# A change to a kernel

A Trainium2 kernel in raw Bass. Each change is traced through the code before it is run; then its result is given, and at the end why.

## The inputs

From the reference program:

~~~python
kernel_name = 'mk_adj_ffn_d1_adj_r2_6eced2'
~~~

The reference program's inputs, by name, type and shape:

~~~text
x: float32 [2048, 512]
adj: float32 [2048, 2048]
L0_ffn_shared_w1: float32 [1024, 512]
L0_ffn_shared_w2: float32 [512, 1024]
L0_ffn_expert_w1: float32 [8, 1024, 512]
L0_ffn_expert_w2: float32 [8, 512, 1024]
L0_ffn_router_w: float32 [8, 512]
L0_ffn_ln_gamma: float32 [512]
L0_ffn_ln_beta: float32 [512]
~~~

## The kernel

This version passes the check below. Parts that the changes do not touch are left out, as marked.

~~~python
from contextlib import ExitStack
import concourse.bass as bass
from concourse import mybir
ALU = mybir.AluOpType
ACT = mybir.ActivationFunctionType
F32 = mybir.dt.float32
F16 = mybir.dt.float16
BF16 = mybir.dt.bfloat16
I32 = mybir.dt.int32
AX_X = mybir.AxisListType.X
ds = bass.ds
P = 128
N = 2048
D = 512
F = 1024
E = 8
UNITS = E + 1
NT = N // P
DB = D // P
FB = F // P
EPS = 1e-5
QMIN = 1e-5
Z_GROUPS = [(0, 8, (0, 1, 2, 3, 4, 5, 6, 7)), (8, 4, (0, 1, 2, 3)), (12, 4, (0, 1, 4, 5))]
Y_GROUPS = [(0, 6), (6, 6), (12, 4)]
G0_COLS = Z_GROUPS[0][1] * P
REST = N - G0_COLS
UNROLL = 4
A_SCALE = 256.0
U_SCALE = 16.0
CHUNK = 1024
CHUNKS = UNITS * F * D // (P * CHUNK)
ROUNDS = 4
ROUND_STEPS = 2 * NT // ROUNDS
EARLY = 6
EARLY0 = CHUNKS - ROUNDS * EARLY
MACROS = 12
STEPS = len(Y_GROUPS) * NT // MACROS
CH = CHUNKS // MACROS
KINDS = CH + 1
ROUTED_TILES = N // P + E - 1
TILES = NT + ROUTED_TILES
BASE_W = D + 1
RING = 4
AHEAD = RING - 1
PAD = N
def build(nc, x, adj, adj_t, w1, w2, router_t, gamma, beta, out):
    with ExitStack() as ctx:
        def sb(name, shape, dt):
            return ctx.enter_context(nc.sbuf_tensor(name, shape, dt))
        def sem(name):
            return ctx.enter_context(nc.semaphore(name))
        x1_dram = nc.dram_tensor("x1_scratch", [N, D], F32, kind="Internal").ap()
        h_dram = nc.dram_tensor("h_scratch", [N + P, 2 * D], F16, kind="Internal").ap()
        base_dram = nc.dram_tensor("base_scratch", [N + P, BASE_W], F32, kind="Internal").ap()
        s2_dram = nc.dram_tensor("s2_scratch", [UNITS, D], F32, kind="Internal").ap()
        region = sb("region", [P, 2 * CHUNKS * CHUNK], F16)
        w1t = region[:, 0:CHUNKS * CHUNK]
        w2t = region[:, CHUNKS * CHUNK:2 * CHUNKS * CHUNK]
        o = 0
        s_hi = region[:, o:o + NT * REST]; o += NT * REST
        s_lo = region[:, o:o + NT * REST]; o += NT * REST
        u_hi = region[:, o:o + NT * D]; o += NT * D
        u_lo = region[:, o:o + NT * D]; o += NT * D
        a_in = region[:, o:o + 4 * 2 * N].bitcast(F32).rearrange("p (b n) -> p b n", b=4); o += 8 * N
        t_in = region[:, o:o + 2 * 2 * N].bitcast(F32).rearrange("p (b n) -> p b n", b=2)
        late1 = 24 * CHUNK
        xg_r = w1t[:, late1:late1 + 12 * CHUNK].bitcast(F32).rearrange("p (t d) -> p t d", d=D)
# ... lines 68 to 77 left out
        HL = Y_GROUPS[0][1] * P
# ... lines 79 to 81 left out
        raw = work[:, 6144:6144 + 4096].bitcast(F32).rearrange("p (b n) -> p b n", b=2)
# ... lines 83 to 87 left out
        hrow = work[:, 10240:12288].rearrange("p (b n) -> p b n", b=2)
        gb = sb("gb", [P, 2, D], F32)
        xb = sb("xb", [P, 2, D], F32)
        raw_early = [raw[:, 0, :], raw[:, 1, :], xb[:, :, :].rearrange("p b d -> p (b d)")]
        hb = sb("hb", [P, 2, 2 * D], F16)
        ident = sb("ident", [P, P], F16)
        ident2 = sb("ident2", [P, P], F16)
# ... lines 95 to 115 left out
        def late(shape, dt=F32):
            n = 1
            for v in shape:
                n *= v
            words = n if dt != F16 else n // 2
            v = zf[:, taken[0]:taken[0] + words]
            taken[0] += words
            v = v.bitcast(dt) if dt != F32 else v
            return v.rearrange("p (a b) -> p a b", a=shape[0]) if len(shape) == 2 else v
# ... lines 125 to 152 left out
        bank = [ctx.enter_context(nc.psum_tensor(f"bank{i}", [P, 512], F32)) for i in range(8)]
        acc = [bank[i][:, :] for i in range(8)]
# ... lines 155 to 187 left out
        p2_step = sem("p2_step")
        raw_loaded = [sem("raw_loaded0"), sem("raw_loaded1")]
        early_loaded = [sem(f"early_loaded{i}") for i in range(3)]
# ... lines 191 to 197 left out
        x1_ok = sem("x1_ok")
        x1_stored = sem("x1_stored")
        ln_seq = sem("ln_seq")
        ln_var = sem("ln_var")
# ... lines 202 to 252 left out
        w1_c = w1.rearrange("u (c b p) d -> (u c) p b d", b=2, p=P)
        w2_c = w2.rearrange("u (c p) f -> (u c) p f", p=P)
        DEG = 3
        XOPS = 3 * UNROLL + 1
        LN_OPS = 3
        WOPS1, WOPS2 = 3, 3
        WOPS = CH * WOPS1 + WOPS2
        EARLY_OPS = EARLY * WOPS2
        EARLY_CHUNKS = ROUNDS * EARLY
        def slot_count(n, b):
            return (n - b) * 8
        def early(rnd, s):
            return EARLY * rnd + s, 2, EARLY0 + EARLY * rnd + s
        def later(m, s):
            return (EARLY_CHUNKS + KINDS * m + s,) + ((1, CH * m + s) if s < CH else (2, m))
        block = ctx.enter_context(nc.Block())
        @block.sync
        def _(sp):
            sp.dma_start(xhat[:, 0:UNROLL, :], x_t[:, 0:UNROLL, :]).then_inc(x_in[0], 16)
            def load_a(j, s, first):
                if not first:
                    sp.wait_ge(slo_ok, j - 3)
                sp.dma_start(a_in[:, s, :], adj_j[ds(j, 1), :, :].rearrange("a p n -> (a p) n")).then_inc(a_loaded[s], 16)
                if not (first and s < 2):
                    sp.wait_ge(sum_ok, j - 1)
                    sp.wait_ge(rest_ok, j - 1)
                sp.dma_start(t_in[:, s % 2, :], adjt_j[ds(j, 1), :, :].rearrange("a p n -> (a p) n")
                             ).then_inc(t_loaded[s % 2], 16)
            load_a(0, 0, True)
            def load_x(batch):
                sp.dma_start(xhat[:, ds(UNROLL * batch, UNROLL), :], x_t[:, ds(UNROLL * batch, UNROLL), :]
                             ).then_inc(x_in[1], 16)
# ... lines 285 to 295 left out
            sp.dma_start(gb[:, 0, :], gamma.rearrange("(a d) -> a d", a=1).to_broadcast([P, D])).then_inc(small_in, 16)
            sp.dma_start(gb[:, 1, :], beta.rearrange("(a d) -> a d", a=1).to_broadcast([P, D])).then_inc(small_in, 16)
            sp.dma_start(rt[:, :, :], router_t.rearrange("(b p) e -> p b e", p=P)).then_inc(small_in, 16)
            def load_early(rnd, s, first):
                q, kind, c = early(rnd, s)
                if not first:
                    sp.wait_ge(tern_ok, q - 2)
                sp.dma_start(raw_early[s % 3], w2_c[ds(c, 1), :, :].rearrange("c p f -> (c p) f")
                             ).then_inc(early_loaded[s % 3], 16)
            def load_w(chunk, b):
                q, kind, c = chunk
                sp.wait_ge(tern_ok, q - 1)
                if kind == 1:
                    sp.dma_start(raw[:, b, :].rearrange("p (a d) -> p a d", a=2),
                                 w1_c[ds(c, 1), :, :, :].rearrange("c p b d -> (c p) b d")).then_inc(raw_loaded[b], 16)
                else:
                    sp.dma_start(raw[:, b, :], w2_c[ds(c, 1), :, :].rearrange("c p f -> (c p) f")
                                 ).then_inc(raw_loaded[b], 16)
            for s in range(EARLY):
                load_early(0, s, s < 3)
            with sp.Fori(1, ROUNDS) as rnd:
                for s in range(EARLY):
                    load_early(rnd, s, False)
            def macro(g, m, first):
                c0, nc_ = Y_GROUPS[g][0] * P, Y_GROUPS[g][1] * P
                for s in range(STEPS):
                    if not (first and s < 2):
                        sp.wait_ge(atlo_ok, STEPS * m + s - 1)
                    j = STEPS * (m - g * NT // STEPS) + s
                    sp.dma_start(at[:, s % 2, 0:nc_],
                                 adjt_j[ds(j, 1), :, c0:c0 + nc_].rearrange("a p n -> (a p) n")
                                 ).then_inc(at_loaded[s % 2], 16)
                    load_w(later(m, s), s % 2)
            sp.wait_ge(z_acc, 1)
            for g in range(3):
                m0 = g * NT // STEPS
                macro(g, m0, g == 0)
                if g == 0:
                    sp.wait_ge(z_acc, 3)
                    sp.dma_start(xg_r[:, :, :], x_t[:, 0:12, :]).then_inc(xg_in, 16)
                with sp.Fori(m0 + 1, m0 + NT // STEPS) as m:
                    macro(g, m, False)
# ... lines 338 to 341 left out
            def load_shared(n, b):
                sp.wait_ge(h_stored[b], slot_count(n, b) + 16)
                sp.dma_start(hrow[:, b, :], h_dram[ds(n * P, P), :]).then_inc(hrow_in[b], 16)
            def load_base(n, b):
                sp.dma_start(s2bc[:, b, :], s2_dram[0:1, :].to_broadcast([P, D])).then_inc(s2_in[b], 16)
                sp.dma_start(base_t[:, b, 0:D], x1_dram[ds(n * P, P), :]).then_inc(base_in[b], 16)
# ... lines 348 to 356 left out
            def next_shared(n, b):
                sp.wait_ge(tr2_ok, n - 1)
                load_shared(n, b)
            def next_base(n, b, i):
                sp.wait_ge(y_stored[b], 16 * i)
                load_base(n, b)
# ... lines 363 to 381 left out
            def pool_wait(s, value):
                pool.wait_ge(s, value)
                pool.sem_inc(pool_waits, 1)
# ... lines 385 to 397 left out
            def x_root(batch):
                pool.wait_ge(xv_ok, batch + 1)
                nc.gpsimd.tensor_tensor(r4[:, 1, :], r4[:, 0, :], power[:, :], ALU.pow).then_inc(xr_ok, 1)
            def sum_rest(i, s):
                pool.wait_ge(a_loaded[s], 16 * i + 16)
                pool.wait_ge(t_loaded[s % 2], 32 * i + 16 * (s // 2) + 16)
                nc.gpsimd.tensor_tensor(a_in[:, s, G0_COLS:N], a_in[:, s, G0_COLS:N], t_in[:, s % 2, G0_COLS:N],
                                        ALU.add).then_inc(rest_ok, 1)
# ... lines 406 to 457 left out
            def tokens(n, b, use):
                at_ = idx[:, 2 * use + b:2 * use + b + 1]
                nc.gpsimd.tensor_copy(at_, lst[:, ds(n - NT, 1)]).then_inc(idx_ok[use], 1)
                pool_wait(idx_ok[use], n - NT + 1)
                return bass.IndirectOffsetOnAxis(ap=at_, axis=0)
            def gather_h(n, b):
                pool.indirect_dma_start(out=hrow[:, b, :], out_offset=None, in_=h_dram,
                                        in_offset=tokens(n, b, 0)).then_inc(hrow_got[b], 16)
            def gather_base(n, b):
                pool.indirect_dma_start(out=base_t[:, b, :], out_offset=None, in_=base_dram,
                                        in_offset=tokens(n, b, 1)).then_inc(base_got[b], 16)
            def scatter(n, b):
                pool_wait(y_ok, n + 1)
                pool.indirect_dma_start(out=out, out_offset=tokens(n, b, 2), in_=o_t[:, b, :], in_offset=None,
                                        bounds_check=N - 1, oob_is_err=False).then_inc(out_stored[b], 16)
            def turn(n, b):
                pool_wait(tr2_ok, n + 2)
                gather_h(n + 3, 1 - b)
                scatter(n, b)
                gather_base(n + 2, b)
# ... lines 478 to 496 left out
        def _(act):
            def split_s(j, b, first):
                act.wait_ge(sum_ok, j + 1)
                if not (first and j < 2):
                    act.wait_ge(p1_step, j - 1)
                    act.wait_ge(deg_ok, j - 1)
                nc.scalar.activation(hl_z[:, b % 2, 0, :], a_in[:, b, 0:G0_COLS], ACT.Copy, scale=A_SCALE,
                                     accum_out=rs[:, b % 2, 0:1]).then_inc(shi_ok, 1)
                act.wait_ge(rest_ok, j + 1)
                nc.scalar.activation(s_hi[:, ds(j * REST, REST)], a_in[:, b, G0_COLS:N], ACT.Copy, scale=A_SCALE,
                                     accum_out=rs[:, b % 2, 1:2]).then_inc(shi_ok, 1)
            for s in range(UNROLL):
                split_s(s, s, True)
# ... lines 510 to 512 left out
            def z_high(g):
                t0, count, banks = Z_GROUPS[g]
                act.wait_ge(z_acc, g + 1)
                for k in range(count):
                    nc.scalar.activation(z_hi[:, t0 + k, :], acc[banks[k]], ACT.Copy,
                                         scale=dinvz[:, t0 + k:t0 + k + 1]).then_inc(zhi_ok, 1)
            def sums(chunk, b, src, first=False):
                q, kind, c = chunk
                if not first:
                    act.wait_ge(tern_ok, q - 1)
                for a in range(2):
                    if not (isinstance(q, int) and q == 0 and a == 0):
                        act.wait_ge(abs_ok, 2 * q + a)
                    nc.scalar.activation(junk[:, :], src[:, a * D:(a + 1) * D], ACT.Abs,
                                         accum_out=asum[:, b, a:a + 1]).then_inc(abs_ok, 1)
            def store_w(chunk, b):
                q, kind, c = chunk
                act.wait_ge(tr_ok, q + 1)
                dst = w1t if kind == 1 else w2t
                nc.scalar.activation(dst[:, ds(c * CHUNK, CHUNK)], pst[b], ACT.Copy).then_inc(wt_ok, 1)
            act.wait_ge(dinvz_ok, 1)
            z_high(0)
            LAG = 3
            def early_round(rnd, first):
                for s in range(EARLY):
                    if not (first and s < LAG):
                        store_w(early(rnd, s - LAG) if s >= LAG else early(rnd - 1, s - LAG + EARLY), (s - LAG) % 2)
                    act.wait_ge(early_loaded[s % 3], 32 * rnd + 16 * (s // 3) + 16)
                    sums(early(rnd, s), s % 2, raw_early[s % 3], first and s < 2)
            early_round(0, True)
            early_round(1, False)
            z_high(1)
            early_round(2, False)
            early_round(3, False)
            z_high(2)
            def high(g, J, b, first=False):
                nc_ = Y_GROUPS[g][1] * P
                act.wait_ge(at_loaded[b], 8 * (J - b) + 16)
                if not first:
                    act.wait_ge(p2_step, J - 1)
                nc.scalar.activation(hl[:, b, 0, 0:nc_], at[:, b, 0:nc_], ACT.Copy, scale=A_SCALE).then_inc(athi_ok, 1)
            def macro(g, m, first, norm_t=None, x1_from=None):
                for s in range(STEPS):
                    b = s % 2
                    if s != 1 or x1_from is None:
                        high(g, STEPS * m + s, b, first and s < 2)
                    if isinstance(m, int) and m == 8 and s == LAG:
                        act.wait_ge(x1_stored, 32)
                    if s >= LAG:
                        store_w(later(m, s - LAG), (s - LAG) % 2)
                    elif first:
                        store_w(early(ROUNDS - 1, s - LAG + EARLY), (s - LAG) % 2)
                    else:
                        store_w(later(m - 1, s - LAG + KINDS), (s - LAG) % 2)
                    act.wait_ge(raw_loaded[b], 32 * m + 16 * (s // 2) + 16)
                    sums(later(m, s), b, raw[:, b, :])
                    if s == 0 and norm_t is not None:
                        for e in range(2):
                            h_high(norm_t + e, e)
                    if s == 0 and x1_from is not None:
                        high(g, STEPS * m + 1, 1)
                        store_x1(g - 1, x1_from)
            def h_high(t, b):
                act.wait_ge(h_ok, t + 1)
                if not (isinstance(t, int) and t < 2):
                    act.wait_ge(h_stored[b], slot_count(t, b))
                nc.scalar.activation(hb[:, b, 0:D], xb[:, b, :], ACT.Copy).then_inc(hhi_ok, 1)
            def store_x1(g, xg):
                t0, count = Y_GROUPS[g]
                act.wait_ge(x1_ok, t0 + count)
                act.dma_start(x1_t[:, t0:t0 + count, :], xg).then_inc(x1_stored, 16)
            macro(0, 0, True)
            with act.Fori(1, 4) as m:
                macro(0, m, False)
            macro(1, 4, False, x1_from=xg_r[:, 0:6, :])
            macro(1, 5, False)
            with act.Fori(6, 8) as m:
                macro(1, m, False, 2 * m - 12)
            macro(2, 8, False, 4, x1_from=xg_r[:, 6:12, :])
            macro(2, 9, False)
            with act.Fori(10, MACROS) as m:
                macro(2, m, False, 2 * m - 14)
            act.wait_ge(ln_var, 12)
            for s in range(KINDS - LAG, KINDS):
                store_w(later(MACROS - 1, s), s % 2)
            for b in range(2):
                h_high(10 + b, b)
            store_x1(2, xg_z)
            def columns(n, r, used):
                act.wait_ge(tr2_ok, n + 1)
                if used is not None:
                    act.wait_ge(m1_ok, used)
                nc.scalar.activation(ht[r], ps_ht, ACT.Copy).then_inc(ht_ok, 1)
            def tile(n, b, lead):
                for half in range(2):
# ... lines 608 to 616 left out
            def shared_store(n, b):
                act.wait_ge(y_ok, n + 1)
                act.dma_start(base_dram[ds(n * P, P), 0:D], base_t[:, b, 0:D]).then_inc(y_stored[b], 16)
# ... lines 620 to 656 left out
        def _(dve):
            def chained(ins, s, value):
                ins.then_inc(s, 1)
                dve.wait_ge(s, value)
            dve.wait_ge(consts, 5)
            def x_stats(batch, s):
                t = UNROLL * batch + s
                chained(nc.vector.bn_stats(st4[:, s, :], xhat[:, ds(t, 1), :].rearrange("p a d -> p (a d)")),
                        xh_seq, XOPS * batch + 2 * s + 1)
                dve.sem_inc(dve_waits, 1)
                nc.vector.bn_aggr(mv4[:, s, :], st4[:, s, :]).then_inc(xh_seq, 1)
            def x_normed(batch):
                dve.wait_ge(xh_seq, XOPS * batch + 2 * UNROLL)
                nc.vector.tensor_scalar(r4[:, 0, :], mv4[:, :, 1], EPS, None, ALU.add).then_inc(xv_ok, 1)
                dve.wait_ge(xr_ok, batch + 1)
                chained(nc.vector.tensor_scalar(r4[:, 2, :], r4[:, 1, :], U_SCALE, None, ALU.mult),
                        xh_seq, XOPS * batch + 2 * UNROLL + 1)
                for s in range(UNROLL):
                    xs = xhat[:, ds(UNROLL * batch + s, 1), :].rearrange("p a d -> p (a d)")
                    nc.vector.tensor_scalar(xs, xs, mv4[:, s, 0:1], r4[:, 2, s:s + 1],
                                            ALU.subtract, ALU.mult).then_inc(xh_seq, 1)
            def sum_s(i, s):
                j = UNROLL * i + s
                dve.wait_ge(a_loaded[s], 16 * i + 16)
                dve.wait_ge(t_loaded[s % 2], 32 * i + 16 * (s // 2) + 16)
                nc.vector.tensor_tensor(a_in[:, s, 0:G0_COLS], a_in[:, s, 0:G0_COLS], t_in[:, s % 2, 0:G0_COLS],
                                        ALU.add).then_inc(sum_ok, 1)
            def finish(i, s):
# ... lines 685 to 688 left out
                def step(ins):
                    n[0] += 1
                    chained(ins, deg_seq, DEG * j + n[0])
# ... lines 692 to 694 left out
                nc.vector.tensor_scalar(safe, deg, 1e-30, None, ALU.max).then_inc(deg_ok, 1)
                nc.vector.scalar_tensor_tensor(out=hl_z[:, b, 1, :], in0=a_in[:, s, 0:G0_COLS], scalar=A_SCALE,
                                               in1=hl_z[:, b, 0, :], op0=ALU.mult, op1=ALU.subtract)
                nc.vector.scalar_tensor_tensor(out=s_lo[:, ds(j * REST, REST)], in0=a_in[:, s, G0_COLS:N],
                                               scalar=A_SCALE, in1=s_hi[:, ds(j * REST, REST)], op0=ALU.mult,
                                               op1=ALU.subtract).then_inc(slo_ok, 1)
                dve.wait_ge(deg_root, j + 1)
                step(nc.vector.scalar_tensor_tensor(out=dinv[:, ds(j, 1)], in0=deg, scalar=0.0, in1=root,
# ... lines 703 to 735 left out
            def z_low(g):
                t0, count, banks = Z_GROUPS[g]
                dve.wait_ge(z_acc, g + 1)
                for k in range(count):
                    dve.wait_ge(zhi_ok, t0 + k + 1)
                    nc.vector.scalar_tensor_tensor(out=z_lo[:, t0 + k, :], in0=acc[banks[k]],
                                                   scalar=dinvz[:, t0 + k:t0 + k + 1], in1=z_hi[:, t0 + k, :],
                                                   op0=ALU.mult, op1=ALU.subtract).then_inc(zlo_ok, 1)
            def ternary(chunk, b, base, done, src, first=False):
                q, kind, c = chunk
                n = done
                dve.wait_ge(abs_ok, 2 * q + 2)
                if kind == 1:
                    k, width, scale, total = 2, D, s1[:, ds(2 * c, 2)], asum[:, b, 0:2]
                else:
                    k, width, scale, total = 1, F, s2[:, ds(c, 1)], thr[:, b, 0, 1:2]
                    nc.vector.tensor_scalar(total, asum[:, b, 0:1], asum[:, b, 1:2], None, ALU.add).then_inc(w_seq, 1)
                    n += 1
                    dve.wait_ge(w_seq, base + n)
                nc.vector.tensor_scalar(scale, total, 1.0 / width, QMIN, ALU.mult, ALU.max)
                nc.vector.tensor_scalar(thr[:, b, 1, 0:k], total, -0.5 / width, -0.5 * QMIN, ALU.mult, ALU.min)
                nc.vector.tensor_scalar(thr[:, b, 0, 0:k], total, 0.5 / width, 0.5 * QMIN, ALU.mult,
                                        ALU.max).then_inc(w_seq, 1)
                n += 1
                dve.wait_ge(w_seq, base + n)
                if not first:
                    dve.wait_ge(tr_ok, q - 1)
                for a in range(k):
                    cols = slice(a * width, (a + 1) * width)
                    nc.vector.tensor_scalar(tern[:, b, cols], src[:, cols], thr[:, b, 1, a:a + 1], None,
                                            ALU.is_lt).then_inc(w_seq, 1)
                for a in range(k):
                    n += 1
                    dve.wait_ge(w_seq, base + n)
                    cols = slice(a * width, (a + 1) * width)
                    ins = nc.vector.scalar_tensor_tensor(out=tern[:, b, cols], in0=src[:, cols],
                                                         scalar=thr[:, b, 0, a:a + 1], in1=tern[:, b, cols],
                                                         op0=ALU.is_gt, op1=ALU.subtract)
                ins.then_inc(tern_ok, 1)
                return n
            def early_round(rnd):
                done = 0
                for s in range(EARLY):
                    done = ternary(early(rnd, s), s % 2, EARLY_OPS * rnd, done, raw_early[s % 3], rnd == 0 and s < 2)
            z_low(0)
            early_round(0)
            early_round(1)
# ... lines 783 to 786 left out
            def norm_parts(part, t):
                if isinstance(t, int) and t >= 12:
                    x1 = [xg_z[:, t - 12 + b, :] for b in range(2)]
                else:
                    x1 = [xg_r[:, ds(t + b, 1), :].rearrange("p a d -> p (a d)") for b in range(2)]
                n = 5 * t + (4 if part == 1 else 0)
                src = x1
                if part:
                    src = [xb[:, b, :] for b in range(2)]
                    dve.wait_ge(ln_root, t + part)
                    for b in range(2):
                        nc.vector.tensor_scalar(src[b], x1[b] if part == 1 else src[b], mvb[:, b, 0:1], rb[:, b, 1:2],
                                                ALU.subtract, ALU.mult).then_inc(ln_seq if part == 1 else ln_normed, 1)
                if part == 2:
                    return
                for b in range(2):
                    if part == 1:
                        dve.wait_ge(ln_seq, n + 1 + b)
                    nc.vector.bn_stats(stb[:, b, :], src[b]).then_inc(ln_seq, 1)
                n += 2 if part == 1 else 0
                for b in range(2):
                    dve.wait_ge(ln_seq, n + 1 + b)
                    dve.sem_inc(dve_waits, 1)
                    nc.vector.bn_aggr(mvb[:, b, :], stb[:, b, :]).then_inc(ln_seq, 1)
                dve.wait_ge(ln_seq, n + 4)
                nc.vector.tensor_scalar(rb[:, :, 0], mvb[:, :, 1], EPS, None, ALU.add).then_inc(ln_var, 1)
            def low(g, J, b):
                nc_ = Y_GROUPS[g][1] * P
                dve.wait_ge(athi_ok, J + 1)
                nc.vector.scalar_tensor_tensor(out=hl[:, b, 1, 0:nc_], in0=at[:, b, 0:nc_], scalar=A_SCALE,
                                               in1=hl[:, b, 0, 0:nc_], op0=ALU.mult, op1=ALU.subtract).then_inc(atlo_ok, 1)
            def macro(g, m, norm_t=None, x1_from=None):
                done = 0
                for s in range(STEPS):
                    b = s % 2
                    if s != 1 or x1_from is None:
                        low(g, STEPS * m + s, b)
                    if s == 0 and x1_from is not None:
                        x1_of_group(g - 1, x1_from)
                        low(g, STEPS * m + 1, 1)
                    done = ternary(later(m, s), b, ROUNDS * EARLY_OPS + WOPS * m, done, raw[:, b, :])
                    if norm_t is not None and s < 3:
                        norm_parts(s, norm_t)
            def x1_of_group(g, xg):
                t0, count = Y_GROUPS[g]
                x_rows = xg if g < 2 else raw[:, :, :].rearrange("p b (t d) -> p (b t) d", d=D)
                if g < 2:
                    dve.wait_ge(xg_in, 16)
                dve.wait_ge(p2_step, NT * (g + 1))
                for k in range(count):
                    if g == 2 and k % 2 == 0:
                        dve.wait_ge(xz_in[k // 2], 16)
                    nc.vector.scalar_tensor_tensor(out=xg[:, k, :], in0=acc[k], scalar=1.0 / (A_SCALE * U_SCALE),
                                                   in1=x_rows[:, k, :], op0=ALU.mult, op1=ALU.add).then_inc(x1_ok, 1)
            macro(0, 0)
            with dve.Fori(1, 4) as m:
                macro(0, m)
            macro(1, 4, x1_from=xg_r[:, 0:6, :])
            with dve.Fori(5, 8) as m:
                macro(1, m, 2 * m - 10)
            macro(2, 8, x1_from=xg_r[:, 6:12, :])
            with dve.Fori(9, 12) as m:
                macro(2, m, 2 * m - 12)
            x1_of_group(2, xg_z)
            r_n = [0]
            def rstep(ins):
                r_n[0] += 1
                chained(ins, r_seq, r_n[0])
# ... lines 855 to 860 left out
            LO = 4
# ... lines 862 to 881 left out
                def step(ins):
                    k[0] += 1
                    chained(ins, l_seq, LO * n + k[0])
# ... lines 885 to 909 left out
            def shared_tile(n, r, routes=(), norms=()):
                lead = min(n, 2) if isinstance(n, int) else 2
                tile(n, r % 2, True, lead, 0, norms)
                if not (isinstance(n, int) and n == 0):
                    output(n - 1, (r + 1) % 2, True, lead)
                for t in routes:
                    route(t)
# ... lines 917 to 929 left out
            def rs_(ins):
                q[0] += 1
                chained(ins, rt_seq, q[0])
# ... lines 933 to 982 left out
            def load_unit(n):
                return dve.value_load(unit[0:1, ds(n, 1)], min_val=0, max_val=UNITS - 1)
# ... lines 985 to 1000 left out
        def _(pe):
            def parts(dst, a_hi, a_lo, b_hi, b_lo, start):
                nc.tensor.matmul(dst, a_hi, b_hi, start=start, stop=False, skip_group_check=True)
                nc.tensor.matmul(dst, a_hi, b_lo, start=False, stop=False, skip_group_check=True)
                return nc.tensor.matmul(dst, a_lo, b_hi, start=False, stop=False, skip_group_check=True)
            def block_j(j, s, start):
                pe.wait_ge(u_ok, 2 * j + 2)
                for k in range(Z_GROUPS[0][1]):
                    c = slice(k * P, (k + 1) * P)
                    last = parts(acc[k], hl_z[:, s % 2, 0, c], hl_z[:, s % 2, 1, c], u_hi[:, ds(j * D, D)],
                                 u_lo[:, ds(j * D, D)], start)
                last.then_inc(p1_step, 1)
            pe.wait_ge(consts, 5)
            def add_identity(g, u, start, tiles=None, left=()):
                t0, count, banks = Z_GROUPS[g]
                for k in tiles or range(count):
                    t = t0 + k
                    if k < len(left):
                        pe.wait_ge(zlo_ok, left[k])
                    last = nc.tensor.matmul(acc[banks[k]], ident2[:, :], u[:, t * D:(t + 1) * D], start=start,
                                            stop=False, skip_group_check=True)
                return last
            def turn_w(chunk, b, first):
                q, kind, c = chunk
                pe.wait_ge(tern_ok, q + 1)
                if not first:
                    pe.wait_ge(wt_ok, q - 1)
                for k in range(8):
                    dst = (k % 4) * 2 + k // 4 if kind == 1 else k
                    last = nc.tensor.transpose(pst[b][:, dst * P:(dst + 1) * P], tern[:, b, k * P:(k + 1) * P], ident[:, :])
                last.then_inc(tr_ok, 1)
# ... lines 1032 to 1036 left out
            with pe.Fori(2, NT // UNROLL) as i:
                for s in range(UNROLL):
                    block_j(UNROLL * i + s, s, False)
            add_identity(0, u_lo, False, (Z_GROUPS[0][1] - 1,)).then_inc(z_acc, 1)
            def early_round(g, rnd, first):
                t0, count, banks = Z_GROUPS[g]
                for k8 in range(ROUND_STEPS):
                    j = ROUND_STEPS * (rnd - 2 * (g - 1)) + k8
                    for k in range(count):
                        a0 = j * REST + ((t0 + k) * P - G0_COLS)
                        parts(acc[banks[k]], s_hi[:, ds(a0, P)], s_lo[:, ds(a0, P)], u_hi[:, ds(j * D, D)],
                              u_lo[:, ds(j * D, D)], False)
                    if k8 < EARLY and not (first and k8 == 0):
                        turn_w(early(rnd, k8 - 1) if k8 else early(rnd - 1, EARLY - 1), (k8 - 1) % 2, first and k8 <= 2)
            add_identity(1, u_hi, True, left=(1, 2, 3, 4))
            early_round(1, 0, True)
            early_round(1, 1, False)
            add_identity(1, u_lo, False).then_inc(z_acc, 1)
            add_identity(2, u_hi, True, left=(9, 10))
            with pe.Fori(2, 4) as rnd:
                early_round(2, rnd, False)
            add_identity(2, u_lo, False).then_inc(z_acc, 1)
            def macro(g, m, first):
                t0, count = Y_GROUPS[g]
                for s in range(STEPS):
                    b = s % 2
                    late_turn = first and g and s == 1
                    if s:
                        if not late_turn:
                            turn_w(later(m, s - 1), (s - 1) % 2, False)
                    elif isinstance(m, int) and m == 0:
                        turn_w(early(ROUNDS - 1, EARLY - 1), 1, False)
                    else:
                        turn_w(later(m - 1, KINDS - 1), 1, False)
                    pe.wait_ge(atlo_ok, STEPS * m + s + 1)
                    j = STEPS * (m - g * NT // STEPS) + s
                    zj_hi = z_hi[:, ds(j, 1), :].rearrange("p a d -> p (a d)")
                    zj_lo = z_lo[:, ds(j, 1), :].rearrange("p a d -> p (a d)")
                    for k in range(count):
                        if first and s == 0 and g == 0 and k in Z_GROUPS[2][2]:
                            pe.wait_ge(zlo_ok, 13 + Z_GROUPS[2][2].index(k))
                        if first and s == 0 and g:
                            pe.wait_ge(x1_ok, Y_GROUPS[g - 1][0] + k + 1)
                        c = slice(k * P, (k + 1) * P)
                        last = parts(acc[k], hl[:, b, 0, c], hl[:, b, 1, c], zj_hi, zj_lo, first and s == 0)
                    last.then_inc(p2_step, 1)
                    if late_turn:
                        turn_w(later(m, 0), 0, False)
            for g in range(3):
                m0 = g * NT // STEPS
                macro(g, m0, True)
                with pe.Fori(m0 + 1, m0 + NT // STEPS) as m:
                    macro(g, m, False)
            turn_w(later(MACROS - 1, KINDS - 1), 1, False)
            def rows_to_columns(n, b, shared):
                if shared:
                    pe.wait_ge(hrow_in[b], slot_count(n, b) + 16)
                else:
                    pe.wait_ge(hrow_got[b], slot_count(n - NT, b) + 16)
                if not (isinstance(n, int) and n == 0):
                    pe.wait_ge(ht_ok, n)
                for k in range(2 * DB):
                    last = nc.tensor.transpose(ps_ht[:, k * P:(k + 1) * P], hrow[:, b, k * P:(k + 1) * P], ident[:, :])
                last.then_inc(tr2_ok, 1)
# ... lines 1101 to 1137 left out
            def shared_first(n, r):
                first_product(n, r, min(n, 2) if isinstance(n, int) else 2, 0)
            def shared_second(n, r):
                second_product(n, r % 2, min(n, 2) if isinstance(n, int) else 2, 0)
# ... lines 1142 to 1189 left out
            def load_unit(n):
                return pe.value_load(unit[0:1, ds(n, 1)], min_val=0, max_val=UNITS - 1)
            def routed_turn(n, b):
                first_product(n, b, 2, load_unit(n))
                rows_to_columns(n + 1, 1 - b, False)
                second_product(n - 1, 1 - b, 2, load_unit(n - 1))
# ... lines 1196 to 1204 left out
def kernel(x, adj, L0_ffn_shared_w1, L0_ffn_shared_w2, L0_ffn_expert_w1, L0_ffn_expert_w2, L0_ffn_router_w,
# ... lines 1206 to 1220 left out
    args = [nc.dram_tensor(f"in_{k}", v.shape, mybir.dt.from_np(v.dtype), kind="ExternalInput").ap()
            for k, v in arrays.items()]
    out = nc.dram_tensor("out", (N, D), F32, kind="ExternalOutput").ap()
# ... lines 1224 to 1227 left out
~~~

## The check

Each version is built for the chip and then run in the instruction-level simulator with its race detector on. The run must end, and the outputs must be finite and agree with the reference within bounds. A version can fail by a data race, a semaphore race, a deadlock, NaN or inf, wrong values, a read of memory that it has not written, or a refusal by the build. The simulator fills memory that was never written with NaN and refuses most reads of bytes that still belong to an earlier tile. The race detector takes semaphore waits and drains, with what follows from them, as order. Queue order serves between TensorE's matmuls and transposes, except in the row-tile case below; on another engine it does not order a compute instruction's write after an earlier compute instruction's read, whatever the distance. It also counts as data races, when nothing orders them, two engines on one PSUM bank and 32-partition quadrant, reads included; two matmuls from different row tiles of one tiling mode into one bank and quadrant; and two Pool instructions in which different Q7 cores both read or both write the same 16 partitions, the cores being counted from each operand's start partition. A wait on an engine's compute instruction covers its earlier compute instructions. Most reads of SBUF or PSUM bytes last written under another tensor's name are refused, padding included.

## Change 1, to the kernel above

~~~diff
--- before.py
+++ after.py
@@ -32,11 +32,12 @@
 ROUNDS = 4
 ROUND_STEPS = 2 * NT // ROUNDS
 EARLY = 6
+EARLY_W1 = 2
 EARLY0 = CHUNKS - ROUNDS * EARLY
 MACROS = 12
 STEPS = len(Y_GROUPS) * NT // MACROS
-CH = CHUNKS // MACROS
-KINDS = CH + 1
+IDLE = 8
+MIXED = 4
 ROUTED_TILES = N // P + E - 1
 TILES = NT + ROUTED_TILES
 BASE_W = D + 1
@@ -57,8 +58,8 @@
         w1t = region[:, 0:CHUNKS * CHUNK]
         w2t = region[:, CHUNKS * CHUNK:2 * CHUNKS * CHUNK]
         o = 0
-        s_hi = region[:, o:o + NT * REST]; o += NT * REST
-        s_lo = region[:, o:o + NT * REST]; o += NT * REST
+        HALF = REST // 2
+        kept = region[:, o:o + 2 * NT * REST].rearrange("p (g h j n) -> p g h j n", g=2, h=2, j=NT); o += 2 * NT * REST
         u_hi = region[:, o:o + NT * D]; o += NT * D
         u_lo = region[:, o:o + NT * D]; o += NT * D
         a_in = region[:, o:o + 4 * 2 * N].bitcast(F32).rearrange("p (b n) -> p b n", b=4); o += 8 * N
@@ -88,7 +89,7 @@
         hrow = work[:, 10240:12288].rearrange("p (b n) -> p b n", b=2)
         gb = sb("gb", [P, 2, D], F32)
         xb = sb("xb", [P, 2, D], F32)
-        raw_early = [raw[:, 0, :], raw[:, 1, :], xb[:, :, :].rearrange("p b d -> p (b d)")]
+        raw_early = [xb[:, :, :].rearrange("p b d -> p (b d)"), raw[:, 0, :], raw[:, 1, :]]
         hb = sb("hb", [P, 2, 2 * D], F16)
         ident = sb("ident", [P, P], F16)
         ident2 = sb("ident2", [P, P], F16)
@@ -255,16 +256,25 @@
         DEG = 3
         XOPS = 3 * UNROLL + 1
         LN_OPS = 3
-        WOPS1, WOPS2 = 3, 3
-        WOPS = CH * WOPS1 + WOPS2
-        EARLY_OPS = EARLY * WOPS2
-        EARLY_CHUNKS = ROUNDS * EARLY
+        WOPS = 3
+        EARLY_CHUNKS = ROUNDS * EARLY + 2 * EARLY_W1
         def slot_count(n, b):
             return (n - b) * 8
+        def early_count(rnd):
+            return EARLY if rnd < 2 else EARLY + EARLY_W1
         def early(rnd, s):
-            return EARLY * rnd + s, 2, EARLY0 + EARLY * rnd + s
-        def later(m, s):
-            return (EARLY_CHUNKS + KINDS * m + s,) + ((1, CH * m + s) if s < CH else (2, m))
+            if isinstance(rnd, int) and rnd < 2:
+                return EARLY * rnd + s, 2, EARLY0 + EARLY * rnd + s
+            q = 2 * EARLY + (EARLY + EARLY_W1) * (rnd - 2) + s
+            return (q, 1, EARLY_W1 * (rnd - 2) + s) if s < EARLY_W1 else (q, 2, EARLY0 + EARLY * rnd + s - EARLY_W1)
+        def later(g, m, s):
+            q = EARLY_CHUNKS + STEPS * m + s
+            if s == STEPS - 1:
+                return q, 2, m
+            if isinstance(m, int) and m == MIXED and s == STEPS - 2:
+                return q, 2, EARLY0 - 1
+            before = m <= MIXED if isinstance(m, int) else g == 0
+            return q, 1, (2 * EARLY_W1 if before else 2 * EARLY_W1 - 1) + (STEPS - 1) * m + s
         block = ctx.enter_context(nc.Block())
         @block.sync
         def _(sp):
@@ -296,12 +306,15 @@
             sp.dma_start(gb[:, 0, :], gamma.rearrange("(a d) -> a d", a=1).to_broadcast([P, D])).then_inc(small_in, 16)
             sp.dma_start(gb[:, 1, :], beta.rearrange("(a d) -> a d", a=1).to_broadcast([P, D])).then_inc(small_in, 16)
             sp.dma_start(rt[:, :, :], router_t.rearrange("(b p) e -> p b e", p=P)).then_inc(small_in, 16)
-            def load_early(rnd, s, first):
+            def load_early(rnd, s):
                 q, kind, c = early(rnd, s)
-                if not first:
+                if q >= 3:
                     sp.wait_ge(tern_ok, q - 2)
-                sp.dma_start(raw_early[s % 3], w2_c[ds(c, 1), :, :].rearrange("c p f -> (c p) f")
-                             ).then_inc(early_loaded[s % 3], 16)
+                if kind == 1:
+                    sp.dma_start(raw_early[q % 3].rearrange("p (a d) -> p a d", a=2),
+                                 w1_c[c, :, :, :]).then_inc(early_loaded[q % 3], 16)
+                else:
+                    sp.dma_start(raw_early[q % 3], w2_c[c, :, :]).then_inc(early_loaded[q % 3], 16)
             def load_w(chunk, b):
                 q, kind, c = chunk
                 sp.wait_ge(tern_ok, q - 1)
@@ -311,11 +324,9 @@
                 else:
                     sp.dma_start(raw[:, b, :], w2_c[ds(c, 1), :, :].rearrange("c p f -> (c p) f")
                                  ).then_inc(raw_loaded[b], 16)
-            for s in range(EARLY):
-                load_early(0, s, s < 3)
-            with sp.Fori(1, ROUNDS) as rnd:
-                for s in range(EARLY):
-                    load_early(rnd, s, False)
+            for rnd in range(ROUNDS):
+                for s in range(early_count(rnd)):
+                    load_early(rnd, s)
             def macro(g, m, first):
                 c0, nc_ = Y_GROUPS[g][0] * P, Y_GROUPS[g][1] * P
                 for s in range(STEPS):
@@ -325,7 +336,8 @@
                     sp.dma_start(at[:, s % 2, 0:nc_],
                                  adjt_j[ds(j, 1), :, c0:c0 + nc_].rearrange("a p n -> (a p) n")
                                  ).then_inc(at_loaded[s % 2], 16)
-                    load_w(later(m, s), s % 2)
+                    if not (isinstance(m, int) and m == IDLE):
+                        load_w(later(g, m - (g == 2), s), s % 2)
             sp.wait_ge(z_acc, 1)
             for g in range(3):
                 m0 = g * NT // STEPS
@@ -503,7 +515,8 @@
                 nc.scalar.activation(hl_z[:, b % 2, 0, :], a_in[:, b, 0:G0_COLS], ACT.Copy, scale=A_SCALE,
                                      accum_out=rs[:, b % 2, 0:1]).then_inc(shi_ok, 1)
                 act.wait_ge(rest_ok, j + 1)
-                nc.scalar.activation(s_hi[:, ds(j * REST, REST)], a_in[:, b, G0_COLS:N], ACT.Copy, scale=A_SCALE,
+                nc.scalar.activation(kept[:, :, 0, ds(j, 1), :].rearrange("p g j n -> p g (j n)"),
+                                     a_in[:, b, G0_COLS:N].rearrange("p (g n) -> p g n", g=2), ACT.Copy, scale=A_SCALE,
                                      accum_out=rs[:, b % 2, 1:2]).then_inc(shi_ok, 1)
             for s in range(UNROLL):
                 split_s(s, s, True)
@@ -533,17 +546,19 @@
             act.wait_ge(dinvz_ok, 1)
             z_high(0)
             LAG = 3
-            def early_round(rnd, first):
-                for s in range(EARLY):
-                    if not (first and s < LAG):
-                        store_w(early(rnd, s - LAG) if s >= LAG else early(rnd - 1, s - LAG + EARLY), (s - LAG) % 2)
-                    act.wait_ge(early_loaded[s % 3], 32 * rnd + 16 * (s // 3) + 16)
-                    sums(early(rnd, s), s % 2, raw_early[s % 3], first and s < 2)
-            early_round(0, True)
-            early_round(1, False)
+            def early_round(rnd):
+                for s in range(early_count(rnd)):
+                    q = early(rnd, s)[0]
+                    if q >= LAG:
+                        store_w(early(rnd, s - LAG) if s >= LAG else early(rnd - 1, s - LAG + early_count(rnd - 1)),
+                                (q - LAG) % 2)
+                    act.wait_ge(early_loaded[q % 3], 16 * (q // 3) + 16)
+                    sums(early(rnd, s), q % 2, raw_early[q % 3], q < 2)
+            early_round(0)
+            early_round(1)
             z_high(1)
-            early_round(2, False)
-            early_round(3, False)
+            early_round(2)
+            early_round(3)
             z_high(2)
             def high(g, J, b, first=False):
                 nc_ = Y_GROUPS[g][1] * P
@@ -556,16 +571,18 @@
                     b = s % 2
                     if s != 1 or x1_from is None:
                         high(g, STEPS * m + s, b, first and s < 2)
-                    if isinstance(m, int) and m == 8 and s == LAG:
-                        act.wait_ge(x1_stored, 32)
+                    past = g == 2 and not (isinstance(m, int) and m == IDLE)
+                    mm = m - past
                     if s >= LAG:
-                        store_w(later(m, s - LAG), (s - LAG) % 2)
+                        if not (isinstance(m, int) and m == IDLE):
+                            store_w(later(g, mm, s - LAG), (s - LAG) % 2)
                     elif first:
-                        store_w(early(ROUNDS - 1, s - LAG + EARLY), (s - LAG) % 2)
-                    else:
-                        store_w(later(m - 1, s - LAG + KINDS), (s - LAG) % 2)
-                    act.wait_ge(raw_loaded[b], 32 * m + 16 * (s // 2) + 16)
-                    sums(later(m, s), b, raw[:, b, :])
+                        store_w(early(ROUNDS - 1, s - LAG + early_count(ROUNDS - 1)), (s - LAG) % 2)
+                    elif not (isinstance(m, int) and m == IDLE + 1):
+                        store_w(later(g, mm - 1, s - LAG + STEPS), (s - LAG) % 2)
+                    if not (isinstance(m, int) and m == IDLE):
+                        act.wait_ge(raw_loaded[b], 32 * mm + 16 * (s // 2) + 16)
+                        sums(later(g, mm, s), b, raw[:, b, :])
                     if s == 0 and norm_t is not None:
                         for e in range(2):
                             h_high(norm_t + e, e)
@@ -585,18 +602,17 @@
             with act.Fori(1, 4) as m:
                 macro(0, m, False)
             macro(1, 4, False, x1_from=xg_r[:, 0:6, :])
+            act.wait_ge(x1_stored, 16)
             macro(1, 5, False)
             with act.Fori(6, 8) as m:
                 macro(1, m, False, 2 * m - 12)
             macro(2, 8, False, 4, x1_from=xg_r[:, 6:12, :])
-            macro(2, 9, False)
+            act.wait_ge(x1_stored, 32)
+            macro(2, 9, False, 6)
             with act.Fori(10, MACROS) as m:
-                macro(2, m, False, 2 * m - 14)
-            act.wait_ge(ln_var, 12)
-            for s in range(KINDS - LAG, KINDS):
-                store_w(later(MACROS - 1, s), s % 2)
-            for b in range(2):
-                h_high(10 + b, b)
+                macro(2, m, False, 2 * m - 12)
+            for s in range(STEPS - LAG, STEPS):
+                store_w(later(2, MACROS - 2, s), s % 2)
             store_x1(2, xg_z)
             def columns(n, r, used):
                 act.wait_ge(tr2_ok, n + 1)
@@ -695,8 +711,9 @@
                 nc.vector.tensor_scalar(safe, deg, 1e-30, None, ALU.max).then_inc(deg_ok, 1)
                 nc.vector.scalar_tensor_tensor(out=hl_z[:, b, 1, :], in0=a_in[:, s, 0:G0_COLS], scalar=A_SCALE,
                                                in1=hl_z[:, b, 0, :], op0=ALU.mult, op1=ALU.subtract)
-                nc.vector.scalar_tensor_tensor(out=s_lo[:, ds(j * REST, REST)], in0=a_in[:, s, G0_COLS:N],
-                                               scalar=A_SCALE, in1=s_hi[:, ds(j * REST, REST)], op0=ALU.mult,
+                kept_j = [kept[:, :, h, ds(j, 1), :].rearrange("p g j n -> p g (j n)") for h in range(2)]
+                nc.vector.scalar_tensor_tensor(out=kept_j[1], in0=a_in[:, s, G0_COLS:N].rearrange("p (g n) -> p g n", g=2),
+                                               scalar=A_SCALE, in1=kept_j[0], op0=ALU.mult,
                                                op1=ALU.subtract).then_inc(slo_ok, 1)
                 dve.wait_ge(deg_root, j + 1)
                 step(nc.vector.scalar_tensor_tensor(out=dinv[:, ds(j, 1)], in0=deg, scalar=0.0, in1=root,
@@ -741,9 +758,9 @@
                     nc.vector.scalar_tensor_tensor(out=z_lo[:, t0 + k, :], in0=acc[banks[k]],
                                                    scalar=dinvz[:, t0 + k:t0 + k + 1], in1=z_hi[:, t0 + k, :],
                                                    op0=ALU.mult, op1=ALU.subtract).then_inc(zlo_ok, 1)
-            def ternary(chunk, b, base, done, src, first=False):
+            def ternary(chunk, b, src, first=False):
                 q, kind, c = chunk
-                n = done
+                base, n = WOPS * q, 0
                 dve.wait_ge(abs_ok, 2 * q + 2)
                 if kind == 1:
                     k, width, scale, total = 2, D, s1[:, ds(2 * c, 2)], asum[:, b, 0:2]
@@ -771,12 +788,12 @@
                     ins = nc.vector.scalar_tensor_tensor(out=tern[:, b, cols], in0=src[:, cols],
                                                          scalar=thr[:, b, 0, a:a + 1], in1=tern[:, b, cols],
                                                          op0=ALU.is_gt, op1=ALU.subtract)
+                assert n == WOPS
                 ins.then_inc(tern_ok, 1)
-                return n
             def early_round(rnd):
-                done = 0
-                for s in range(EARLY):
-                    done = ternary(early(rnd, s), s % 2, EARLY_OPS * rnd, done, raw_early[s % 3], rnd == 0 and s < 2)
+                for s in range(early_count(rnd)):
+                    q = early(rnd, s)[0]
+                    ternary(early(rnd, s), q % 2, raw_early[q % 3], q < 2)
             z_low(0)
             early_round(0)
             early_round(1)
@@ -791,6 +808,8 @@
                     x1 = [xg_r[:, ds(t + b, 1), :].rearrange("p a d -> p (a d)") for b in range(2)]
                 n = 5 * t + (4 if part == 1 else 0)
                 src = x1
+                if part == 0:
+                    dve.wait_ge(x1_ok, t + 2)
                 if part:
                     src = [xb[:, b, :] for b in range(2)]
                     dve.wait_ge(ln_root, t + part)
@@ -816,7 +835,6 @@
                 nc.vector.scalar_tensor_tensor(out=hl[:, b, 1, 0:nc_], in0=at[:, b, 0:nc_], scalar=A_SCALE,
                                                in1=hl[:, b, 0, 0:nc_], op0=ALU.mult, op1=ALU.subtract).then_inc(atlo_ok, 1)
             def macro(g, m, norm_t=None, x1_from=None):
-                done = 0
                 for s in range(STEPS):
                     b = s % 2
                     if s != 1 or x1_from is None:
@@ -824,7 +842,8 @@
                     if s == 0 and x1_from is not None:
                         x1_of_group(g - 1, x1_from)
                         low(g, STEPS * m + 1, 1)
-                    done = ternary(later(m, s), b, ROUNDS * EARLY_OPS + WOPS * m, done, raw[:, b, :])
+                    if not (isinstance(m, int) and m == IDLE):
+                        ternary(later(g, m - (g == 2), s), b, raw[:, b, :])
                     if norm_t is not None and s < 3:
                         norm_parts(s, norm_t)
             def x1_of_group(g, xg):
@@ -844,9 +863,10 @@
             macro(1, 4, x1_from=xg_r[:, 0:6, :])
             with dve.Fori(5, 8) as m:
                 macro(1, m, 2 * m - 10)
-            macro(2, 8, x1_from=xg_r[:, 6:12, :])
-            with dve.Fori(9, 12) as m:
-                macro(2, m, 2 * m - 12)
+            macro(2, 8, 6, x1_from=xg_r[:, 6:12, :])
+            with dve.Fori(9, MACROS - 1) as m:
+                macro(2, m, 2 * m - 10)
+            macro(2, MACROS - 1)
             x1_of_group(2, xg_z)
             r_n = [0]
             def rstep(ins):
@@ -1043,11 +1063,17 @@
                 for k8 in range(ROUND_STEPS):
                     j = ROUND_STEPS * (rnd - 2 * (g - 1)) + k8
                     for k in range(count):
-                        a0 = j * REST + ((t0 + k) * P - G0_COLS)
-                        parts(acc[banks[k]], s_hi[:, ds(a0, P)], s_lo[:, ds(a0, P)], u_hi[:, ds(j * D, D)],
-                              u_lo[:, ds(j * D, D)], False)
-                    if k8 < EARLY and not (first and k8 == 0):
-                        turn_w(early(rnd, k8 - 1) if k8 else early(rnd - 1, EARLY - 1), (k8 - 1) % 2, first and k8 <= 2)
+                        s_jk = [kept[:, g - 1, h, ds(j, 1), k * P:(k + 1) * P].rearrange("p j n -> p (j n)")
+                                for h in range(2)]
+                        parts(acc[banks[k]], *s_jk, u_hi[:, ds(j * D, D)], u_lo[:, ds(j * D, D)], False)
+                    if k8 < (EARLY if g == 1 else EARLY + EARLY_W1) and not (first and k8 == 0):
+                        if k8:
+                            chunk = early(rnd, k8 - 1)
+                        elif g == 1:
+                            chunk = early(0, EARLY - 1)
+                        else:
+                            chunk = (2 * EARLY + (EARLY + EARLY_W1) * (rnd - 2) - 1, 2, None)
+                        turn_w(chunk, (k8 - 1) % 2, first and k8 <= 2)
             add_identity(1, u_hi, True, left=(1, 2, 3, 4))
             early_round(1, 0, True)
             early_round(1, 1, False)
@@ -1060,14 +1086,14 @@
                 t0, count = Y_GROUPS[g]
                 for s in range(STEPS):
                     b = s % 2
-                    late_turn = first and g and s == 1
-                    if s:
-                        if not late_turn:
-                            turn_w(later(m, s - 1), (s - 1) % 2, False)
-                    elif isinstance(m, int) and m == 0:
-                        turn_w(early(ROUNDS - 1, EARLY - 1), 1, False)
-                    else:
-                        turn_w(later(m - 1, KINDS - 1), 1, False)
+                    late_turn = first and g == 1 and s == 1
+                    idle = isinstance(m, int) and m == IDLE
+                    if s and not (late_turn or idle):
+                        turn_w(later(g, m - (g == 2), s - 1), (s - 1) % 2, False)
+                    elif s == 0 and isinstance(m, int) and m == 0:
+                        turn_w(early(ROUNDS - 1, early_count(ROUNDS - 1) - 1), 1, False)
+                    elif s == 0 and not (isinstance(m, int) and m == IDLE + 1):
+                        turn_w(later(g, m - 1 - (g == 2 and not idle), STEPS - 1), 1, False)
                     pe.wait_ge(atlo_ok, STEPS * m + s + 1)
                     j = STEPS * (m - g * NT // STEPS) + s
                     zj_hi = z_hi[:, ds(j, 1), :].rearrange("p a d -> p (a d)")
@@ -1081,13 +1107,15 @@
                         last = parts(acc[k], hl[:, b, 0, c], hl[:, b, 1, c], zj_hi, zj_lo, first and s == 0)
                     last.then_inc(p2_step, 1)
                     if late_turn:
-                        turn_w(later(m, 0), 0, False)
+                        turn_w(later(g, m, 0), 0, False)
             for g in range(3):
                 m0 = g * NT // STEPS
                 macro(g, m0, True)
-                with pe.Fori(m0 + 1, m0 + NT // STEPS) as m:
+                if g == 2:
+                    macro(g, IDLE + 1, False)
+                with pe.Fori(m0 + 1 + (g == 2), m0 + NT // STEPS) as m:
                     macro(g, m, False)
-            turn_w(later(MACROS - 1, KINDS - 1), 1, False)
+            turn_w(later(2, MACROS - 2, STEPS - 1), 1, False)
             def rows_to_columns(n, b, shared):
                 if shared:
                     pe.wait_ge(hrow_in[b], slot_count(n, b) + 16)
~~~

### Trace

1. The diff, hunk by hunk.
- Constants: `EARLY_W1=2`, `IDLE=8`, `MIXED=4`; `CH`, `KINDS` removed.
- `s_hi`/`s_lo` become one `kept` view [p, g, h, j, n] of the same size.
- `raw_early` rotates: `xb` becomes slot 0.
- `early`, `later` and `WOPS` are renumbered; early rounds 2 and 3 gain two w1 chunks each.
- SP: early loads unrolled; macro 8 loads no weight.
- ACT: `split_s` writes `kept`; stores, sums, `x1_stored` waits and `h_high` move.
- DVE: `kept_j`, `ternary` base, a new `x1_ok` wait, norms one macro earlier.
- PE: `kept` operands; turns shifted; macro 9 peeled.

2. Chunk totals. CHUNKS = 9·1024·512/(128·1024) = 36; EARLY0 = 36−24 = 12; STEPS = 3·16/12 = 4; the old KINDS was 4. The early count is 6+6+8+8 = 28 = `EARLY_CHUNKS`. Later macros number 11 (12 minus IDLE), 44 chunks, so 72 in all, which is 36+36.

3. Coverage. Early w2 covers 12..35 and early w1 covers 0..3. Later w2 at s=3 is m = 0..10; chunk 11 is `EARLY0 - 1` at m=4, s=2. Later w1 starts at 4+3m+s for m ≤ 4: m=0 gives 4..6, m=3 gives 13..15, m=4 gives 16,17. Afterwards it is 3+3m+s: m=5 gives 18..20, m=10 gives 33..35. All 36 appear once.

4. Does `before` hold for register m? Group 0 Fori m=1..3 has g==0, so True. ACT calls `later(g, mm-1, ...)` for integer m=5, giving int 4: mixed is recognised. DVE's group 1 loop is `dve.Fori(5, 8)`, passing register m in 5..7 with g=1: False, correct. On PE, group 1 loops Fori(5,8) and at s=0 calls `later(1, m-1, STEPS-1)`; s=3 depends only on m, so kind 2 is right. On ACT, `macro(1, 5)` is an int and Fori starts at 6, whose `later(1, mm-1, 1..3)` covers 5 and 6: False, correct. ACT `macro(1,4)` at s<3 calls later(1,3,...) with int 3 ≤ 4: True, correct. In group 2 mm−1 is at least 7.

5. Group 2 ACT. m=8: past=0, mm=8; s<3 stores later(2,7,1..3); s=3 skips; no sums. m=9: past=1, mm=8; s<3 stores nothing; s=3 stores later(2,8,0). m=10: mm=9, s<3 stores later(2,8,1..3). The tail stores later(2,10,1..3). Every chunk is stored once. At m=9, `wait_ge(raw_loaded[b], 32·8+16·(s//2)+16)`: eight prior macros put two loads on each slot, 32 each, so this matches.

6. PE turns. m=8, s=0: idle, so later(2,7,3). s=1..3 skip. m=9 is int IDLE+1, so s=0 skips, and s=1..3 turn later(2,8,0..2). Register m from 10: s=0 turns later(2, m−2, 3), which is 8 at m=10. The last turn is later(2,10,3). At m=4, `late_turn` skips s=1 and turns later(1,4,0) after the step. Turn order remains by q. In group 1, s=0 calls `m - 1 - False`. Fine.

7. Parity of buffers. Early uses q%2; EARLY_CHUNKS=28 is even and STEPS is even, so later q%2 = s%2. In early_round on PE, buffer (k8−1)%2: round 2 begins at q=12, even; k8=1 gives q=12, buffer 0. At k8=0 the chunk is 12+8·(rnd−2)−1 = 11 for rnd=2, buffer (−1)%2 = 1. ROUND_STEPS = 8, so k8 = 0..7 all turn; the eighth chunk is turned at the next round's k8=0, or at macro 0 via `early(3, 7)` with q=27. `first and k8 <= 2`: round 0 turns q=0,1 unguarded, as only these use `first`. `early(rnd, ...)` in the PE loop has a register rnd ≥2: the formula yields q, kind 1 or 2, and the chunk index is unused. The `None` there is harmless because `turn_w` reads only q and kind.

8. Early load counts. Slot q%3, count 16·(q//3)+16; SP waits `tern_ok ≥ q−2`, i.e. chunk q−3 ternary done. q is an int for every SP and ACT early call, since rounds are unrolled. `w2_c[c, :, :]` has shape [128, 1024], matching; `w1_c[c]` is [p, 2, 512], matching the view.

9. Early to later handoff on `raw`. Last early: q=25 slot 1 = raw[0], q=26 slot 2 = raw[1], q=27 slot 0 = xb. Later q=28 loads raw[0] after `tern_ok ≥ 27`, so 0..26 are done, including 25. q=29 loads raw[1] after tern 28. Those cover the readers on DVE; ACT's sums are covered since ternary waits `abs_ok`. `xb`'s last reader q=27 precedes the DVE norms, whose first `xb` write follows on DVE in macro 5; ternary of 28 and later has waited on that chain's semaphores, so this is ordered.

10. The early raw slots against what occupied that region: `raw` lies in `work`, whose overlap with p1 buffers is partly unprinted. Previously q=0 loaded raw[0], q=1 raw[1], q=2 xb, all without a wait inside load_early; now q=0 is xb and q=1,2 are raw. The set of three unguarded loads is unchanged, at the same point in SP's queue.

11. Later w1 stores now happen in early rounds: chunks 0..3 of w1t, columns 0..4095 of `region`. During those rounds `kept` occupies columns 0..2·16·1024 = 32768. Does a store land on bytes PE still reads? g index 0 (halves h=0,1) is columns 0..16383, g index 1 is 16384..32767. Group 1 is read by rounds 0,1; group 2 by 2,3. REST=1024, HALF=512, four tiles each, so `k*P` with count 4 fits. Chunks 0..3 write g=0 only. The store of q=12 occurs on ACT at round 2 s=3, after `z_high(1)`, which waits `z_acc ≥ 2`, incremented after the last group 1 matmul. Closed by `act.wait_ge(z_acc, g + 1)`.

12. w2 early stores c=12..35 at 36864+12288 = 49152 and up; u_hi, u_lo lie at 32768..49151, so these are clear. Later stores start at w1 chunk 4 (column 4096) and w2 chunk 0 (36864..). Does w2 chunk 0 or w1 chunk 16+ hit live `kept` or u? The first later store is macro 0 s=3, after `z_high(2)` waits z_acc 3. Closed.

13. xg_r is w1t columns 24576..36863, i.e. w1 chunks 24..35. Rows 0..5 occupy chunks 24..29, rows 6..11 chunks 30..35 (each 1024 f16). Later w1: m=7 gives 24..26, m=8 (mm) 27..29, mm=9 30..32, mm=10 33..35. Chunk 24 (m=7, s=0) is stored at ACT macro 7 s=3. It overwrites xg_r row 0. Who still reads row 0? `x1_stored ≥ 16` covers the DMA. DVE norm for t=0 is `norm_parts(0..1, 0)` in macro 5; macro 7 handles t=4,5. Chunks 25, 26 are stored at macro 8. Ordering to ACT: store of chunk 24 waits tr_ok, which follows tern_ok of macro 7 s=0, after macro 5 on DVE. Closed.

14. Chunks 27..29 (rows 3..5): 27 is stored at m=9 s=3, after macro 7 norm t=4. Chunk 28, 29 at m=10. Rows 6..11: DVE norms are macro 8 t=6,7; 9 t=8,9; 10 t=10,11. Chunk 30 is mm=9, stored at m=10 s=3; row 6 was normed in macro 8. Chunk 31,32 at m=11 s=0,1; row 8 normed macro 9. Chunk 33 (row 9) at m=11 s=3; 34,35 in the tail: rows 10,11 normed in DVE macro 10. Chunk 34's ternary is in macro 11. Closed; `x1_stored ≥ 32` precedes macro 9.

15. h_high pairing: ACT macro 6 t=0, 7 t=2, 8 t=4, 9 t=6, 10 t=8, 11 t=10. DVE macro 5..7 t=0,2,4; 8..10 t=6,8,10. ACT lags one macro, as before in group 1. Does this deadlock? At ACT macro 9 s=0, t=6 needs h_ok from norm in DVE macro 8, which needs low at J up to 34, dependent on ACT macro 8 only. `xb` reuse: DVE macro 8 part 1 writes xb for t=6 while ACT reads t=4 in macro 8 s=0. DVE part 1 waits `ln_root ≥ t+1`, whose Pool producer and other h guards are in the omitted `norm_pair` lines; the same lag held in the loop.

16. In macro 8, part 0 at s=0 runs after `x1_of_group`; `dve.wait_ge(x1_ok, 8)` supplies the same-engine wait for t=6, and 12 ops complete gives at least that. The last read rows are covered for each t.

17. With ternary gone in macro 8, DVE part 1 to part 2 still waits on `ln_root`. `low` writes hl[:,b,1], a WAR of hl against PE; `athi_ok` follows ACT's `p2_step ≥ J−1`, which closes that.

18. Does ACT at m=8 order `x1_of_group`? ACT `high(2, 33)` follows at s=0, needing p2_step 32, from group 1's end. PE s=0 waits atlo 33 and x1_ok, which DVE gives after low 32. No cycle; PE's s=1 turn is idle. For m=4, late_turn is retained.

19. x1_of_group(2) reads `raw` loaded under `xz_in`, whose SP load is unprinted (lines 338 to 341). The chunk total before `xz_in` is still 72, so a final `tern_ok` count is unaffected.

20. `xb` write-after-read against ACT: in macro 8, ACT runs h_high(4), then `high(g, STEPS * m + 1, 1)`; DVE's low(33) waits that `athi_ok` before part 1 of t=6. In macros 9 and 10, high at s=1 also follows h_high, and low at s=1 precedes part 1. This closes the part of step 15 left to `norm_pair`; for t=12, macro 11 does the same.

21. Slot progress at macro 8: PE's turn of q=59 needs `wt_ok ≥ 58`; q=57 is stored at ACT s=0 before `store_x1`. In round 3, q=26 needs 25 stores, and ACT has stored 0..24. No deadlock.

22. `w_seq`: kind 1 gives 1+2, kind 2 gives 1+1+1, so `assert n == WOPS` holds and base 3q is exact.

23. Operand legality: `kept[:, :, 0, ds(j,1), :]` is [128,2,512] with dim 0 the partition; the matmul slices are [128,128]. Merging the size-1 j is the only builder question, and no printed rule forbids it.

24. Forecast: a pass. The riskiest new access is storing w1 chunks 0..3 over `kept`; `act.wait_ge(z_acc, g + 1)` in `z_high(1)` closes it. What remains is unseen lines and the size-1 merge.

Verdict before the run: it passes the check (chance of passing: 80 in 100).

### Result

The version passed the check.

## Why change 1 passed

A near version failed with a data race:

~~~text
RaceCondition: Single-core race (core 0)
READ(region) without proper synchronization with prior op WRITE(region) which is DVE instruction #686, but this READ is only synchronized with DVE instructions through #683.
Prior Instruction I-3830 : DVE TensorScalarPtr wait:S[p2_step]>=32 out=[dt.float32@region_set+15360:[[36864, 128], [1, 512]]] in=[dt.float32@bank0_set:[[512, 128], [1, 512]], 0.000244140625, dt.float32@region_set+15360:[[36864, 128], [1, 512]]] op0=AluOpType.mult reverse0=False op1=AluOpType.add reverse1=False apply_transpose=False is_tensor_scalar_addr=False is_scalar_tensor_tensor=True is_tensor_tensor_scan=False negate_second_output=False  update:S[x1_ok]++1
[cut]
~~~

From that version to this one:

~~~diff
--- before.py
+++ after.py
@@ -809,4 +809,6 @@
                 n = 5 * t + (4 if part == 1 else 0)
                 src = x1
+                if part == 0:
+                    dve.wait_ge(x1_ok, t + 2)
                 if part:
                     src = [xb[:, b, :] for b in range(2)]
~~~

The weakest place is macro 8 on DVE. `macro(2, 8, 6, x1_from=xg_r[:, 6:12, :])` starts norming rows 6 and 7 in the macro that writes them, and `m == IDLE` removes the `ternary` between.

In the kernel before the change, rows 6 and 7 were normed in macro 9. Macro 8's `ternary` calls came after `x1_of_group`, and their `dve.wait_ge(w_seq, base + n)` waits covered those writes.

Now only `low(g, STEPS * m + 1, 1)` lies between. It waits on `athi_ok`, an ACT semaphore that says nothing of the writes of `x1_of_group`.

The near version's message fits. `region_set+15360` is 12288 + 6·512, row 6 of `xg_r`; `bank0_set` is k=0; `S[p2_step]>=32` is g=1; the write increments `x1_ok`. The reader is not named; likely it is the `bn_stats` of t=6.

The added `dve.wait_ge(x1_ok, t + 2)` asks for 8: six rows of group 0 plus rows 6 and 7. The rule, that DVE queue order does not make a read after a write safe, comes from the message together with the repair, which adds only a DVE wait on a DVE write. The Trainium skill's VectorE page agrees in general. It also measured that one intervening DVE op removes the stale read, so harm on a chip in the near version is not shown (not run).

The trace in hindsight. The forecast was right. Step 16 decided it: `dve.wait_ge(x1_ok, 8)` "supplies the same-engine wait for t=6", and 6 + 2 = 8 recounts. Step 17 looked at the waits lost with `ternary`, but for part 1 to part 2 and for `hl` only. Step 10 rested on the partly unprinted `work` layout, step 19 on the unprinted `xz_in` load, and step 15 first leaned on `norm_pair` until step 20 closed it from printed lines. The pass settles the doubt of step 23 about merging the size-1 j and, in the simulator, the unseen lines of steps 10 and 19.

To carry over. When a change skips work on the Vector engine in one loop trip, list the semaphore waits that work contained, and check that each later read there of an earlier Vector write still has a wait or an explicit drain that covers that write.
